# A change to a kernel

A Trainium2 kernel in raw Bass. Each change is traced through the code before it is run; then its result is given, and at the end why.

## The inputs

The reference program's inputs, by name, type and shape:

~~~text
L0_attn_inputs: float32 [8, 512, 256]
L0_attn_W_qkv: float32 [256, 4096]
L0_attn_W_out: float32 [2048, 256]
L0_ffn_alpha: float32 []
L0_ffn_w_gate: float32 [256, 8]
L0_ffn_b_gate: float32 [8]
L0_ffn_W1m: float32 [256, 1024]
L0_ffn_b1m: float32 [1024]
L0_ffn_W2m: float32 [1024, 256]
L0_ffn_b2m: float32 [256]
L0_ffn_W1e: float32 [8, 256, 1024]
L0_ffn_b1e: float32 [8, 1024]
L0_ffn_W2e: float32 [8, 1024, 256]
L0_ffn_b2e: float32 [8, 256]
L1_attn_W_write: float32 [256, 256]
L1_attn_W_read: float32 [256, 256]
L1_attn_decay: float32 [4]
L1_attn_log_alpha: float32 [4]
L1_ffn_g1: float32 [256]
L1_ffn_g2: float32 [256]
L1_ffn_wq: float32 [256, 256]
L1_ffn_wk: float32 [256, 64]
L1_ffn_wv: float32 [256, 64]
L1_ffn_wo: float32 [256, 256]
L1_ffn_gate: float32 [256, 4]
L1_ffn_w1: float32 [4, 256, 768]
L1_ffn_w2: float32 [4, 768, 256]
L1_ffn_w3: float32 [4, 256, 768]
~~~

## The kernel

This version passes the check below. Parts that the changes do not touch are left out, as marked.

~~~python
from contextlib import ExitStack
import concourse.bass as bass
import numpy as np
from concourse import mybir
F32 = mybir.dt.float32
F32R = mybir.dt.float32r
U32 = mybir.dt.uint32
ALU = mybir.AluOpType
ACT = mybir.ActivationFunctionType
AX = mybir.AxisListType
ds = bass.ds
P = 128
B, S, D = 8, 512, 256
# ... lines 14 to 25 left out
    def sem(name):
        held = ctx.enter_context(nc.semaphore(name))
        if spent is not None:
            spent.append(held)
        return held
# ... lines 31 to 36 left out
        sb, ps, sem = hold(ctx, nc, spent)
# ... lines 38 to 144 left out
        sb, ps, sem = hold(ctx, nc, spent)
# ... lines 146 to 215 left out
def network_phase(nc, x_dram, w1_all, w2_all, b1_all, b2_all, ident, rows, coef, xh_dram, xl_dram, acc, x1_dram,
                  spent):
    R = B * NF
    with ExitStack() as ctx:
        sb, ps, sem = hold(ctx, nc)
# ... lines 221 to 259 left out
        def _(sp):
# ... lines 261 to 270 left out
            def load_x(b, par):
                at = b * S
                for to, src in ((xh[par], xh_dram), (xl[par], xl_dram)):
                    sp.dma_start(to[:].bitcast(F32), src[:, :, ds(at, S)]).then_inc(x_loaded[par], 16)
# ... lines 275 to 476 left out
        sb, ps, sem = hold(ctx, nc, spent)
# ... lines 478 to 848 left out
        sb, ps, sem = hold(ctx, nc)
# ... lines 850 to 1098 left out
                    mix(b)
QH = 16
QD = D // QH
KV1 = 4
REP = QH // KV1
VP = 32
STEPS1 = KV1 * REP
PIECES = 3
WIDTH = 2 * S + S // 2
BLOCK_AT = [0, S + P, 2 * S, S]
M_ROW = 3 * QD
PROJ = {"q0": 0, "q1": P, "kk": 2 * P, "v": 3 * P}
PROJ_COLS = 3 * P + KV1 * QD
QUARTER = P // 4
def q_features():
    m, block, half, h, r = np.ix_(range(2), range(2), range(2), range(4), range(QD // 2))
    return (m * P + block * 64 + h * QD + half * (QD // 2) + r).reshape(-1)
def rope_tables():
    inv = (1.0 / 10000.0 ** (np.arange(0, QD, 2, dtype=np.float32) / np.float32(QD))).astype(np.float32)
    angle = (np.arange(S, dtype=np.float32)[:, None] * inv[None, :]).astype(np.float32)
    angle = np.concatenate([angle, angle], -1).T
    cos, sin = np.cos(angle).astype(np.float32), np.sin(angle).astype(np.float32)
    sin[:QD // 2] *= -1.0
    d = q_features()[0:P] % QD
    cos_q, sin_q = cos[d], sin[d]
    cos, sin = np.tile(cos, (P // QD, 1)), np.tile(sin, (P // QD, 1))
    k_table = np.concatenate([cos[:P // 2], sin[:P // 2]])
    return np.ascontiguousarray(np.stack([-0.25 * cos_q, -0.25 * sin_q, k_table], 1).astype(np.float32))
def spread_tables():
    table = np.zeros((P, 2, 4, P), np.float32)
    for n in range(4):
        for r in range(P):
            e, c, d = r // 64, r % 64 // QD, r % QD
            if c < 3:
                first = 64 * ((n // 2 + c // 2) % 2)
                table[first + QUARTER * (d // 8) + 8 * (2 * (n % 2) + e) + d % 8, 0, n, r] = 1.0
                table[(c % 2) * 64 + n * QD + d, 1, n, r] = 1.0
    return table
def attention_phase(nc, w_proj, w_out, g1, ropes, spreads, ident, y, r1, recip_dram):
    with ExitStack() as ctx:
        sb, ps, sem = hold(ctx, nc)
        wp = sb("aa_wp", [P, KT, PROJ_COLS])
        wo = sb("aa_wo", [P, 2, D])
        g1_sb = sb("aa_g1", [P, KT])
        rope = sb("aa_rope", [P, 3, S])
        spread = sb("aa_spread", [P, 2, 4, P], F32R)
        hidden = sb("aa_hidden", [P, S])
        xrT = sb("aa_xrT", [P, KT, S])
        turn1 = sb("aa_turn1", [P, 3, S])
        turn2 = sb("aa_turn2", [P, 3, S])
        xr = turn2[:, 0:2, :].rearrange("p a (i d) -> p (a i) d", d=D)
        ones = turn1[P // 2:P // 2 + QD, 2, :]
        minusT = turn2[P // 2:P // 2 + 2 * REP, 2, :]
        q_parts = sb("aa_q_parts", [P, 2, 2, S], F32R)
        kk = sb("aa_kk", [P, S], F32R)
        v = [sb(f"aa_v{i}", [P, TT, KV1, VP]) for i in range(2)]
        q_all = [sb(f"aa_q{i}", [P, QH // 2, S], F32R) for i in range(2)]
        k_all = [sb(f"aa_k{i}", [P, 2, KV1, S], F32R) for i in range(2)]
        pT = [sb(f"aa_pT{i}", [P, REP, WIDTH]) for i in range(2)]
        o_sb = sb("aa_o", [P, S])
        o_packed = [sb(f"aa_o_packed{i}", [P, S]) for i in range(2)]
        shares = sb("aa_shares", [P, S])
        oT = sb("aa_oT", [P, 2, S])
        nmax = sb("aa_nmax", [P, 2, TT, REP])
        minus = sb("aa_minus", [P, TT, REP, 2], F32R)
        totals = sb("aa_totals", [P, QD])
        recip = sb("aa_recip", [P, QD])
        late = sb("aa_late", [P, P], F32R)
        twice = sb("aa_twice", [P, 2, P], F32R)
        a_ps = [ps(f"aa_a_ps{i}") for i in range(2)]
        b_ps = [ps(f"aa_b_ps{i}") for i in range(3)]
        o_ps = ps("aa_o_ps")
        m_ps = [ps(f"aa_m_ps{i}") for i in range(2)]
        loaded = sem("aa_loaded")
        tables_loaded = sem("aa_tables_loaded")
        consts = sem("aa_consts")
        cleared = sem("aa_cleared")
        ones_placed = sem("aa_ones_placed")
        set_up = sem("aa_set_up")
        xr_made = sem("aa_xr_made")
        made = sem("aa_made")
        dve_out = sem("aa_dve_out")
        act_out = sem("aa_act_out")
        exchanged = sem("aa_exchanged")
        q_turned = sem("aa_q_turned")
        k_turned = sem("aa_k_turned")
        k_low = sem("aa_k_low")
        scored = sem("aa_scored")
        masked = sem("aa_masked")
        parted = sem("aa_parted")
        placed = sem("aa_placed")
        pieced = sem("aa_pieced")
        exped = sem("aa_exped")
        weighed = sem("aa_weighed")
        o_out = sem("aa_o_out")
        packed = sem("aa_packed")
        totals_in = sem("aa_totals_in")
        inverted = sem("aa_inverted")
        recip_out = sem("aa_recip_out")
        shares_in = sem("aa_shares_in")
        normed = sem("aa_normed")
# ... lines 1200 to 1208 stand in the diff
            at = (s, slot)
            if at in SAME:
                return n, SAME[at]
            if at in NEXT and n + 1 < B:
                return n + 1, NEXT[at]
            if at in BEFORE and n > 0:
                return n - 1, BEFORE[at]
            return None
        ORDER = [(0, name) for name in FIRST]
        for n in range(B):
            for s in range(STEPS1):
                ORDER.extend(job for job in (side_job(n, s, 0), side_job(n, s, 1)) if job)
        ORDER.extend((B - 1, name) for name in ("out0", "out1"))
        PLACE = {job: i for i, job in enumerate(ORDER)}
        BY_ACT = [name[0] in "Mkpqx" and name != "kk" for _, name in ORDER]
        def bank_of(n, name):
            return m_ps[PLACE[n, name] % 2]
        def made_by(n, name):
            return PLACE[n, name] + 1
        def out_by(i):
            return BY_ACT[0:i + 1].count(BY_ACT[i])
        def group_of(n, s):
            return n * KV1 + s // REP
        @block.sync
        def _(sp):
            for to, src in ((g1_sb, g1), (wp, w_proj.rearrange("(k p) n -> p k n", p=P))):
                sp.dma_start(to[:], src).then_inc(loaded, 16)
            sp.dma_start(rope[:], ropes).then_inc(tables_loaded, 16)
            sp.dma_start(pT[1][:].rearrange("p h c -> p (h c)")[:, 0:2 * S], spreads.rearrange("p a b c -> p (a b c)")).then_inc(tables_loaded, 16)
            sp.dma_start(wo[:], w_out).then_inc(tables_loaded, 16)
            sp.wait_ge(consts, 4)
            for i in range(2):
                for e in range(2):
                    at = 64 * e + M_ROW
                    for g in range(KV1):
                        sp.dma_start(k_all[i][at:at + QD, e, g, :].bitcast(F32), ones).then_inc(ones_placed, 16)
            def exchange(n, m):
                sp.wait_ge(act_out, out_by(PLACE[n, f"q{m}"]))
                for block in range(4):
                    to, of = QUARTER * block, QUARTER * (block ^ 1)
                    sp.dma_start(turn2[to:to + QUARTER, m, :], turn1[of:of + QUARTER, m, :]).then_inc(exchanged, 16)
            def place(G):
                n, g = divmod(G, KV1)
                sp.wait_ge(act_out, out_by(PLACE[n, f"M{g}"]))
                for h in range(REP):
                    at = 64 * (h % 2) + M_ROW
                    sp.dma_start(q_all[n % 2][at:at + 2, 2 * g + h // 2, :].bitcast(F32),
                                 minusT[2 * h:2 * h + 2, :]).then_inc(placed, 16)
            def pack(G):
                pair, low = G // 2, 64 * (G % 2)
                sp.wait_ge(o_out, G + 1)
                sp.dma_start(totals[:], o_sb[QD:P:VP, :].rearrange("h (j c) -> h j c", c=QD)).then_inc(totals_in, 16)
                if pair >= 2:
                    sp.wait_ge(normed, pair - 1)
                for h in range(REP):
                    at = low + QD * h
                    sp.dma_start(o_packed[pair % 2][at:at + QD, :], o_sb[VP * h:VP * h + QD, :]).then_inc(packed, 16)
            def spread_out(G):
                pair, low = G // 2, 64 * (G % 2)
                sp.wait_ge(inverted, G + 1)
                sp.dma_start(recip_dram[G % 2].rearrange("h (j c) -> (h j) c", c=QD), recip[:]).then_inc(recip_out, 16)
                sp.wait_ge(recip_out, 16 * (G + 1))
                if pair >= 1:
                    sp.wait_ge(normed, pair)
                sp.dma_start(shares[low:low + 64, :], recip_dram[G % 2].rearrange("(h a) c -> h a c", a=1)
                             .broadcast_to([REP, QD, S])).then_inc(shares_in, 16)
            exchange(0, 0)
            exchange(0, 1)
# ... lines 1277 to 1289 stand in the diff
            sp.wait_ge(ones_placed, 16 * 4 * KV1)
            sp.wait_ge(placed, 16 * REP * GROUPS)
            sp.wait_ge(totals_in, 16 * GROUPS)
            sp.wait_ge(packed, 16 * REP * GROUPS)
            sp.wait_ge(shares_in, 16 * GROUPS)
        @block.gpsimd
        def _(pool):
            pool.memset(hidden[:], 0.0).then_inc(consts, 1)
            pool.wait_ge(consts, 1)
            pool.memset(ones, 0.0).then_inc(consts, 1)
            pool.wait_ge(consts, 2)
            pool.memset(pT[0][:, :, 0:S], 0.0).then_inc(cleared, 1)
            pool.affine_select(out=hidden[:], in_=hidden[:], compare_op=ALU.is_ge, fill=BIG, base=S - P,
                               pattern=[[-1, S]], channel_multiplier=1).then_inc(consts, 1)
            pool.wait_ge(consts, 3)
            pool.memset(ones[0:2, :], 1.0).then_inc(consts, 1)
            pool.wait_ge(consts, 4)
            for i in range(2):
                for e in range(2):
                    pool.wait_ge(cleared, 2 * i + e + 1)
                    other = slice(64 - 64 * e, P - 64 * e)
                    pool.tensor_copy(k_all[i][other, e, :, :], pT[0][other, :, 0:S]).then_inc(cleared, 1)
            pool.wait_ge(cleared, 5)
            def turn_k(n):
                pool.wait_ge(dve_out, out_by(PLACE[n, "kk"]))
                low = slice(0, P // 2)
                pool.tensor_tensor(turn1[low, 2, :], turn1[low, 2, :], turn2[low, 2, :], ALU.add).then_inc(k_turned, 1)
                pool.wait_ge(k_turned, 2 * n + 1)
                pool.tensor_scalar(kk[low, :], turn1[low, 2, :], 1.0, 1.0, ALU.mult, ALU.mult).then_inc(k_turned, 1)
                pool.wait_ge(k_turned, 2 * n + 2)
            def turn_q(n, m):
                count = 14 * n + 7 * m
                low, high = slice(0, P // 2), slice(P // 2, P)
                pool.wait_ge(exchanged, 64 * (2 * n + m + 1))
                pool.tensor_tensor(turn1[:, m, :], turn1[:, m, :], rope[:, 0, :], ALU.mult).then_inc(q_turned, 1)
                pool.tensor_tensor(turn2[:, m, :], turn2[:, m, :], rope[:, 1, :], ALU.mult).then_inc(q_turned, 1)
                pool.wait_ge(q_turned, count + 2)
                pool.tensor_tensor(turn1[:, m, :], turn1[:, m, :], turn2[:, m, :], ALU.add).then_inc(q_turned, 1)
                pool.wait_ge(q_turned, count + 3)
                pool.tensor_scalar(q_parts[low, m, 0, :], turn1[low, m, :], 1.0, 1.0, ALU.mult, ALU.mult).then_inc(q_turned, 1)
                pool.tensor_scalar(q_parts[high, m, 1, :], turn1[high, m, :], 1.0, 1.0, ALU.mult, ALU.mult).then_inc(q_turned, 1)
                pool.wait_ge(q_turned, count + 5)
                pool.tensor_tensor(q_parts[high, m, 0, :], turn1[low, m, :], q_parts[low, m, 0, :].bitcast(F32), ALU.subtract)\
                    .then_inc(q_turned, 1)
                pool.wait_ge(q_turned, count + 6)
                pool.tensor_tensor(q_parts[low, m, 1, :], turn1[high, m, :], q_parts[high, m, 1, :].bitcast(F32), ALU.subtract)\
                    .then_inc(q_turned, 1)
                pool.wait_ge(q_turned, count + 7)
            turn_k(0)
            turn_q(0, 0)
            turn_q(0, 1)
            for n in range(1, B):
                turn_k(n)
                turn_q(n, 0)
                turn_q(n, 1)
        @block.scalar
        def _(act):
            def exps(n, s, piece):
                done = (n * STEPS1 + s) * PIECES + piece
                N = S if piece < 2 else S // 2
                if s % REP == 0 and piece == 0 and group_of(n, s) >= 2:
                    act.wait_ge(weighed, group_of(n, s) - 1)
                act.wait_ge(pieced, done + 1)
                act.activation(pT[group_of(n, s) % 2][:, s % REP, piece * S:piece * S + N], b_ps[done % 3][:, 0:N], ACT.Exp, scale=-1.0)\
                    .then_inc(exped, 1)
            def take_k(n, g):
                act.wait_ge(made, made_by(n, f"k{g}"))
                for e in range(2):
                    row = slice(64 * e, 64 * e + M_ROW)
                    ins = act.activation(k_all[n % 2][row, e, g, :], bank_of(n, f"k{g}")[row, :], ACT.Copy)
                ins.then_inc(act_out, 1)
            def take_q(n, i):
                act.wait_ge(made, made_by(n, f"p{i}"))
                act.activation(q_all[n % 2][:, i, :], bank_of(n, f"p{i}")[:], ACT.Copy).then_inc(act_out, 1)
            def take_x(n, k):
                act.wait_ge(made, made_by(n, f"x{k}"))
                act.activation(xrT[:, k, :], bank_of(n, f"x{k}")[:], ACT.Copy, scale=g1_sb[:, k:k + 1]).then_inc(act_out, 1)
            def take_raw(n, m):
                act.wait_ge(made, made_by(n, f"q{m}"))
                act.activation(turn1[:, m, :], bank_of(n, f"q{m}")[:], ACT.Copy).then_inc(act_out, 1)
            def take_minus(n, g):
                act.wait_ge(made, made_by(n, f"M{g}"))
                if n * KV1 + g > 0:
                    act.wait_ge(placed, 16 * REP * (n * KV1 + g))
                act.activation(minusT, bank_of(n, f"M{g}")[0:2 * REP, :], ACT.Copy).then_inc(act_out, 1)
            def take_o(G):
                act.wait_ge(weighed, G + 1)
                if G > 0:
                    act.wait_ge(packed, 16 * REP * G)
                    act.wait_ge(totals_in, 16 * G)
                act.activation(o_sb[:], o_ps[:], ACT.Copy).then_inc(o_out, 1)
            def take(job):
                if job and job[1][0] == "x":
                    take_x(job[0], int(job[1][1]))
                if job and job[1][0] == "q":
                    take_raw(job[0], int(job[1][1]))
                if job and job[1][0] == "M":
                    take_minus(job[0], int(job[1][1]))
                if job and job[1][0] == "k" and job[1] != "kk":
                    take_k(job[0], int(job[1][1]))
                if job and job[1][0] == "p":
                    take_q(job[0], int(job[1][1]))
            act.wait_ge(loaded, 32)
            for name in FIRST:
                take((0, name))
            late = None
            for n in range(B):
                for s in range(STEPS1):
                    G = group_of(n, s)
                    exps(n, s, 0)
                    take(late)
                    exps(n, s, 1)
                    take(side_job(n, s, 0))
                    exps(n, s, 2)
                    late = side_job(n, s, 1)
                    if s % REP == 2 and G > 0:
                        take_o(G - 1)
            take_o(GROUPS - 1)
        @block.vector
        def _(dve):
            low, high = slice(0, P // 2), slice(P // 2, P)
            def make_xr(n, i):
                if n > 0:
                    dve.wait_ge(q_turned, 14 * (n - 1) + 7 * (i // 2) + 7)
                dve.tensor_scalar(xr[:, i, :], y[:, n * TT + i, :], r1[:, n * TT + i:n * TT + i + 1], None, ALU.mult)\
                    .then_inc(xr_made, 1)
            def take_k(n):
                dve.wait_ge(made, made_by(n, "kk"))
                bank = bank_of(n, "kk")
                dve.tensor_tensor(turn1[low, 2, :], bank[low, :], rope[low, 2, :], ALU.mult)
                dve.tensor_tensor(turn2[low, 2, :], bank[high, :], rope[high, 2, :], ALU.mult).then_inc(dve_out, 1)
# ... lines 1421 to 1424 left out
            def low_k(n):
                dve.wait_ge(k_turned, 2 * n + 2)
                dve.tensor_tensor(kk[high, :], turn1[low, 2, :], kk[low, :].bitcast(F32), ALU.subtract).then_inc(k_low, 1)
            def take_out(n, half):
                dve.wait_ge(made, made_by(n, f"out{half}"))
                at = y[:, n * TT + 2 * half:n * TT + 2 * half + 2, :].rearrange("p i d -> p (i d)")
                dve.tensor_tensor(at, bank_of(n, f"out{half}")[:], at, ALU.add).then_inc(dve_out, 1)
            def mask(G, h, i):
                done = (G * REP + h) * TT + i
                N = (i + 1) * P
                dve.wait_ge(scored, done + 1)
                dve.tensor_tensor_reduce(out=a_ps[i % 2][:, 0:N], in0=a_ps[i % 2][:, 0:N], in1=hidden[:, S - N:S], scale=1.0,
                                         scalar=BIG, op0=ALU.add, op1=ALU.min, accum_out=nmax[:, G % 2, i, h:h + 1])\
                    .then_inc(masked, 1)
            def part(G):
                dve.wait_ge(masked, (G + 1) * REP * TT)
                if G > 0:
                    dve.wait_ge(made, made_by((G - 1) // KV1, f"M{(G - 1) % KV1}"))
                dve.tensor_scalar(minus[:, :, :, 0], nmax[:, G % 2], -1.0, None, ALU.mult).then_inc(parted, 1)
                dve.wait_ge(parted, 2 * G + 1)
                dve.scalar_tensor_tensor(out=minus[:, :, :, 1], in0=nmax[:, G % 2], scalar=-1.0,
                                         in1=minus[:, :, :, 0].bitcast(F32), op0=ALU.mult, op1=ALU.subtract)\
                    .then_inc(parted, 1)
            def invert(G):
                dve.wait_ge(totals_in, 16 * (G + 1))
                if G > 0:
                    dve.wait_ge(recip_out, 16 * G)
                dve.reciprocal(recip[:], totals[:]).then_inc(inverted, 1)
            def norm(pair):
                dve.wait_ge(packed, 32 * REP * (pair + 1))
                dve.wait_ge(shares_in, 32 * (pair + 1))
                if pair >= 2:
                    dve.wait_ge(made, made_by(pair // 2 - 1, "out1"))
                dve.tensor_tensor(oT[:, pair % 2, :], o_packed[pair % 2][:], shares[:], ALU.mult).then_inc(normed, 1)
            def take(job):
                if not job:
                    return
                n, name = job
                if name == "kk":
                    take_k(n)
                if name == "v":
                    take_v(n)
                if name[0:3] == "out":
                    take_out(n, int(name[3]))
            for i in range(TT):
                make_xr(0, i)
            for i in range(2):
                dve.memset(v[i][:], 1.0)
            dve.wait_ge(tables_loaded, 48)
            dve.tensor_copy(spread[:].rearrange("p a b c -> p (a b c)"), pT[1][:].rearrange("p h c -> p (h c)")[:, 0:2 * S]).then_inc(set_up, 1)
            for i in range(2):
                dve.tensor_copy(twice[:, i, :], ident[:]).then_inc(set_up, 1)
            take_k(0)
            low_k(0)
            dve.wait_ge(consts, 4)
            dve.tensor_copy(late[:], hidden[:, S - P:S]).then_inc(set_up, 1)
            for h in range(REP):
                for i in range(TT):
                    mask(0, h, i)
                if h == 0:
                    take((0, "v"))
            part(0)
            for h in range(REP):
                for i in range(TT):
                    mask(1, h, i)
            for i in range(TT):
                make_xr(1, i)
            for n in range(B):
                for s in range(STEPS1):
                    G, h = group_of(n, s), s % REP
                    if h == 0 and G + 1 < GROUPS:
                        part(G + 1)
                    if G + 2 < GROUPS:
                        for i in range(2):
                            mask(G + 2, h, i)
                    take(side_job(n, s, 0))
                    if h == 0 and G > 1:
                        invert(G - 2)
                    if h == 2 and G > 2 and G % 2 == 1:
                        norm((G - 3) // 2)
                    if G + 2 < GROUPS:
# ... lines 1506 to 1515 stand in the diff
            take_out(B - 1, 0)
            take_out(B - 1, 1)
        @block.tensor
        def _(pe):
            def bank_free(n, name):
                i = PLACE[n, name] - 2
                if i >= 0:
                    pe.wait_ge(act_out if BY_ACT[i] else dve_out, out_by(i))
            def turn_x(n, k):
                pe.wait_ge(xr_made, n * TT + TT)
                bank_free(n, f"x{k}")
                for i in range(TT):
                    ins = pe.transpose(bank_of(n, f"x{k}")[:, P * i:P * i + P], xr[:, i, P * k:P * k + P], ident[:])
                ins.then_inc(made, 1)
            def project(n, name):
                if name == "kk":
                    pe.wait_ge(act_out, out_by(PLACE[n, "x1"]))
                bank_free(n, name)
                for k in range(KT):
                    ins = pe.matmul(bank_of(n, name)[:], wp[:, k, PROJ[name]:PROJ[name] + P], xrT[:, k, :],
                                    start=(k == 0), stop=(k == KT - 1))
                ins.then_inc(made, 1)
            def project_v(n):
                bank_free(n, "v")
                W = KV1 * QD
                for i in range(TT):
                    for k in range(KT):
                        ins = pe.matmul(bank_of(n, "v")[:, i * W:i * W + W], xrT[:, k, i * P:i * P + P],
                                        wp[:, k, PROJ["v"]:PROJ["v"] + W], start=(k == 0), stop=(k == KT - 1))
                ins.then_inc(made, 1)
            def spread_k(n, g):
                bank_free(n, f"k{g}")
                pe.wait_ge(k_low, n + 1)
                pe.matmul(bank_of(n, f"k{g}")[:], spread[:, 1, g, :], kk[:], start=True, stop=True).then_inc(made, 1)
            def spread_q(n, i):
                bank_free(n, f"p{i}")
                m, pair_of = divmod(i, 4)
                pe.wait_ge(q_turned, 14 * n + 7 * m + 7)
                pe.matmul(bank_of(n, f"p{i}")[:], spread[:, 0, pair_of, :], q_parts[:, m, pair_of // 2, :], start=True, stop=True)\
                    .then_inc(made, 1)
            def turn_minus(n, g):
                bank_free(n, f"M{g}")
                pe.wait_ge(parted, 2 * (n * KV1 + g) + 2)
                for i in range(TT):
                    ins = pe.transpose(bank_of(n, f"M{g}")[0:2 * REP, i * P:i * P + P],
                                       minus[:, i].rearrange("p h c -> p (h c)").bitcast(F32), ident[:])
                ins.then_inc(made, 1)
            def project_out(n, half):
                pe.wait_ge(normed, 2 * n + 2)
                bank_free(n, f"out{half}")
                for i in range(2):
                    at = (2 * half + i) * P
                    for pair in range(2):
                        ins = pe.matmul(bank_of(n, f"out{half}")[:, i * D:i * D + D], oT[:, pair, at:at + P], wo[:, pair, :],
                                        start=(pair == 0), stop=(pair == 1))
                ins.then_inc(made, 1)
            def score(G, h, i):
                n, g = divmod(G, KV1)
                head = g * REP + h
                N = (i + 1) * P
                done = (G * REP + h) * TT + i
                if h == 0 and i == 0:
                    pe.wait_ge(act_out, out_by(max(PLACE[n, f"k{g}"], PLACE[n, f"p{2 * g}"])))
                if h == 2 and i == 0:
                    pe.wait_ge(act_out, out_by(PLACE[n, f"p{2 * g + 1}"]))
                if done >= 2:
                    pe.wait_ge(masked, done - 1)
                pe.matmul(a_ps[i % 2][:, 0:N], q_all[n % 2][:, head // 2, N - P:N], k_all[n % 2][:, head % 2, g, 0:N],
                          start=True, stop=True).then_inc(scored, 1)
            def piece(n, s, part):
                G, h = group_of(n, s), s % REP
                g, par = G % KV1, n % 2
                head = g * REP + h
                done = (n * STEPS1 + s) * PIECES + part
                if h == 0 and part == 0:
                    pe.wait_ge(placed, 16 * REP * (G + 1))
                if done >= 3:
                    pe.wait_ge(exped, done - 2)
                blocks = (((0, 0),), ((1, P), (3, 0)), ((2, 0),))[part]
                for k, at in blocks:
# ... lines 1596 to 1611 left out
            def side(job):
# ... lines 1613 to 1617 left out
                if name == "kk" or name[0] == "q":
# ... lines 1619 to 1621 left out
                if name[0] == "k" and name != "kk":
# ... lines 1623 to 1632 left out
            for name in ("kk", "q0"):
                side((0, name))
            pe.wait_ge(set_up, 1)
            for name in ("k0", "p0", "p1"):
# ... lines 1637 to 1639 left out
            for h in range(REP):
                for i in range(TT):
                    score(0, h, i)
                for name in (("v",), ("q1",), ("k1",), ("p2", "p3", "M0"))[h]:
                    side((0, name))
            for h in range(REP):
                for i in range(TT):
                    score(1, h, i)
                for name in (("k2",), ("k3", "p4"), ("p5",), ("p6", "p7"))[h]:
# ... lines 1649 to 1711 left out
def routing_phase(nc, g2, gate, tables, ident, y, w1, w3, w2, w13_raw, w2_raw, w_loaded, owner, places, shares, xg, got,
# ... lines 1713 to 1715 left out
    with ExitStack() as ctx:
        sb, ps, sem = hold(ctx, nc)
# ... lines 1718 to 1777 left out
        def _(sp):
# ... lines 1779 to 1782 left out
            for to in (rows_dram, acc_dram):
                sp.dma_start(to[T:T + SPARE].rearrange("(n p) d -> p n d", p=P), blank[:]).then_inc(stored, 16)
# ... lines 1785 to 1976 left out
def expert_phase(nc, w1, w3, w2, g2, w13_raw, w2_raw, w_loaded, ident, y, owner, places, shares, xg, got, rows_dram,
                 acc_dram, x1_dram, s_dram, out_dram):
    with ExitStack() as ctx:
        sb, ps, sem = hold(ctx, nc)
# ... lines 1981 to 2033 left out
        def _(sp):
            def load_sides(b):
                for to, at in zip(sides(b), (s_view[b], x_view[b])):
                    sp.dma_start(to, at).then_inc(side_loaded[b], 16)
# ... lines 2038 to 2315 left out
~~~

## The check

Each version is built for the chip and then run in the instruction-level simulator with its race detector on. The run must end, and the outputs must be finite and agree with the reference within bounds. A version can fail by a data race, a semaphore race, a deadlock, NaN or inf, wrong values, a read of memory that it has not written, or a refusal by the build. The simulator fills memory that was never written with NaN and refuses most reads of bytes that still belong to an earlier tile.

## Change 1, to the kernel above

~~~diff
--- before.py
+++ after.py
@@ -1200,9 +1200,9 @@
         block = ctx.enter_context(nc.Block())
         GROUPS = B * KV1
         FIRST = ["x0", "x1", "kk", "q0", "k0", "p0", "p1", "v", "q1", "k1", "p2", "p3", "M0", "k2", "k3", "p4", "p5", "p6", "p7"]
-        NEXT = {(0, 0): "x0", (0, 1): "x1", (1, 1): "kk", (2, 0): "q0", (4, 0): "k0", (3, 1): "v", (4, 1): "p0", (5, 1): "p1",
-                (6, 0): "k1", (7, 1): "p2", (9, 1): "p3", (10, 0): "q1", (10, 1): "k2", (11, 0): "k3", (12, 1): "p4",
-                (13, 0): "M0", (13, 1): "p5", (14, 0): "p6", (15, 0): "p7"}
+        NEXT = {(0, 0): "x0", (0, 1): "x1", (1, 1): "q0", (2, 0): "kk", (2, 1): "q1", (3, 1): "v", (4, 0): "k0",
+                (6, 1): "p0", (7, 1): "p1", (8, 1): "p2", (9, 1): "k1", (10, 0): "p3", (11, 0): "k2", (12, 0): "p4",
+                (12, 1): "k3", (13, 0): "M0", (13, 1): "p5", (14, 0): "p6", (15, 0): "p7"}
         SAME = {(1, 0): "M1", (5, 0): "M2", (9, 0): "M3"}
         BEFORE = {(7, 0): "out0", (8, 0): "out1"}
         def side_job(n, s, slot):
@@ -1277,13 +1277,16 @@
             place(0)
             place(1)
             exchange(1, 0)
+            exchange(1, 1)
             for G in range(GROUPS):
                 if G + 2 < GROUPS:
                     place(G + 2)
                 n, g = divmod(G + 1, KV1)
-                if g % 2 == 0 and n + 1 < B:
-                    exchange(n + 1, g // 2)
+                if g == 0 and n + 1 < B:
+                    exchange(n + 1, 0)
                 pack(G)
+                if g == 0 and n + 1 < B:
+                    exchange(n + 1, 1)
                 spread_out(G)
             sp.wait_ge(loaded, 32)
             sp.wait_ge(tables_loaded, 48)
@@ -1506,10 +1509,10 @@
                         for i in range(2, TT):
                             mask(G + 2, h, i)
                     take(side_job(n, s, 1))
-                    if s == 2 and n + 1 < B:
+                    if s == 3 and n + 1 < B:
                         low_k(n + 1)
-                    if s in (11, 12, 14, 15) and n + 2 < B:
-                        make_xr(n + 2, (11, 12, 14, 15).index(s))
+                    if s in (9, 10, 14, 15) and n + 2 < B:
+                        make_xr(n + 2, (9, 10, 14, 15).index(s))
             invert(GROUPS - 2)
             invert(GROUPS - 1)
             norm(GROUPS // 2 - 1)
~~~

### Trace

1. The hunks in order.
 - `NEXT`: q0 moves from (2,0) to (1,1), kk from (1,1) to (2,0), and q1 from (10,0) to (2,1). p0 to p4 and k1 to k3 also move. This touches `m_ps` parity, `made`, `act_out` and `dve_out` counts.
 - Sync queue: `exchange(1, 1)` moves before the G loop. Inside the loop both exchanges of batch n+1 fall at `g == 0`, around `pack(G)`. This touches `turn1`, `turn2` and `exchanged`.
 - Vector: `low_k(n + 1)` moves to s=3. `make_xr(n + 2, ...)` moves to s=9, 10, 14, 15. This touches `kk` and `xr` (an alias of `turn2[:, 0:2]`).

2. Is the job table complete and collision-free? The new `NEXT` holds x0, x1, q0, kk, q1, v, k0, p0, p1, p2, k1, p3, k2, p4, k3, M0, p5, p6, p7: 19 names, as many as `FIRST`. No key meets `SAME` (1,0), (5,0), (9,0) or `BEFORE` (7,0), (8,0). `PLACE`, `BY_ACT` and the counts derive from the same walk. ACT takes slot 0 in its own step and slot 1 as `late` in the next step before that step's slot 0, so its order equals `ORDER`. The table holds.

3. Does q0 now read `xrT` too early? `project` waits for x1's copy only `if name == "kk"`, and q0 now precedes kk. The local order is x0, x1, M1, q0, kk, q1. `bank_free(n, "q0")` waits for place minus 2, which is x1, an ACT job, so its `act_out` count covers both copies into `xrT`. That wait closes the question. For q1, place minus 2 is q0; for kk it is M1. Each bank is drained before reuse.

4. Are k and q operands ready for the scores? Scores run two groups ahead: group g=0 of n+1 is masked from s=8. It needs k0 (4,0), p0 (6,1), and p1 (7,1) by s=10. Group 1 from s=12 needs k1 (9,1), p2 (8,1), and p3 (10,0) by s=14. Group 2 at the next s=0 needs k2 (11,0), p4 (12,0), then p5 (13,1). Group 3 at the next s=4 needs k3 (12,1), p6, p7. `score` waits on `max(PLACE[k], PLACE[p])`, so the reversed p2/k1 and p4/k3 orders are covered. The PE weighting lines are left out, but these jobs do not add a wait there.

5. The K path: kk is taken by Vector at s=2 slot 0, then Pool runs `turn_k`, then `low_k` at s=3 waits `k_turned >= 2n+2`, and k0 at (4,0) waits `k_low`. The last reader of the old `kk` is k3 at (12,1) of the preceding step batch, earlier on PE than the new kk projection. No cycle and no overwrite.

6. The `xr` alias: `make_xr(n+2, 0..1)` at s=9, 10 waits `q_turned >= 14(n+1)+7`, the end of `turn_q(n+1, 0)`. At s=14, 15 it waits for +14, the end of `turn_q(n+1, 1)`. For n=0 both exchanges are issued before the G loop. For n=1 `exchange(2,1)` stands after `pack(3)`, which needs `o_out >= 4`, from `take_o(3)` at s=2. Vector reaches s=14 much later. Overwriting `turn2[:, m]` by `exchange(n, m)` follows q{m}, which PE issues after the transposes that read `xr`. Those orders close.

7. Can Sync's in-order queue deadlock? Preloop: q0 and q1 of batch 1 come from ACT at s=2 and s=3, and neither needs a later Sync command; placed for G=1 (s=4) is already issued. At G=3: place(5) needs M1 at s=1 of n=1, exchange(2,0) needs q0, pack(3) needs s=2, exchange(2,1) needs q1 taken at s=3, and `spread_out(3)` needs `inverted >= 4` at s=4. G=4 follows with M2 at s=5. The order is monotone. The last pair is at G=23, for batch 7; the total is 16 exchanges, 1024 increments. No hang is found.

8. `q_parts` and `turn1` reuse: `turn_q(n+1, 0)` overwrites what p3 of batch n read, and q0 of n+1 is later on PE. `turn_q(n+1, 1)` overwrites what p7 of n read, again earlier than q1. ACT's rewrite of `turn1[:, m]` follows p0 and p4 of the old batch, whose matmuls waited for `q_turned`. Closed.

9. Who may meet the waits on `exchanged`? Pool is its only waiter: `pool.wait_ge(exchanged, 64 * (2 * n + m + 1))`. Each exchange issues four DMAs of 16. Before the change, batch 0 had p0 before q1 in `FIRST`: `spread_q` waits `q_turned >= 7`, which Pool posts only after passing 64, so `exchange(0,1)` is ordered after that wait. In the old table p0 (4,1) also preceded q1 (10,0). Thus the old second exchange was always issued after Pool had passed the first wait.

10. The same test on the new table, batch 1. Pool waits for 192 in `turn_q(1, 0)`. Exchanges of batch 0 left 128; exchange(1,0) adds 64 to reach 192, and exchange(1,1) adds 64 more to reach 256. The second is issued once `act_out` covers q1 at (2,1). That PE projection waits on q0's ACT copy through `bank_free`; PE's p0 now stands at (6,1), after it. `kk` depends on Pool nowhere, and `low_k` waits only on `turn_k`, which precedes Pool's exchanged wait. `exchange` itself waits only on `act_out`. Nothing orders the second exchange after the wait for 192.

11. Could Sync's queue order close it? The Trainium skill's DMA page says completion is not FIFO per issuing engine, and that two in-flight DMAs sharing one semaphore can fill each other's count, leaving parts of the earlier data stale. So 192 can be met with, for example, 60 increments of exchange(1,0) and 4 of exchange(1,1), while a quarter-block of `turn2[:, 0]` is still landing.

12. Does `pack(G)` between the pair help in the loop? At G=3 Pool waits for 320 and exchange(2,1) lifts the sum toward 384. `pack(3)` waits `o_out` and possibly `normed`, whose chains come from weighting and norms of earlier groups, not from Pool passing 320. The ambiguity repeats for batches 2 to 7. Reads of `turn2[:, 0]` by Pool's multiply would then also be unordered with the DMA, a consequence of the same wait.

13. Forecast: job order, banks, `xrT`, `kk` and queue progress all hold. The fault is the wait on `exchanged` that increments of two unordered exchanges can meet, first at 192. It is a semaphore race in the program's ordering whatever the timing; the stale `turn2` read follows from it, so the semaphore race ranks first.

Verdict before the run: it fails with a semaphore race (chance of passing: 13 in 100).

### Result

The version failed with a semaphore race.

~~~text
SemaphoreRace: Pool (I-7049) waits for semaphore $212 aa_exchanged >= 192, which can be met by SP (I-6386) (incremented it to 144), SP (I-6387) (incremented it to 160), SP (I-6388) (incremented it to 176), SP (I-6389) (incremented it to 192) and also by SP (I-6387) (incremented it to 160), SP (I-6388) (incremented it to 176), SP (I-6389) (incremented it to 192), SP (I-6391) (incremented it to 208): on hardware the wait may pass after either.
~~~

## Trying a fix

Step 10 found it: I-7049 is the wait for 192 in `turn_q(1, 0)`, I-6386 to I-6389 are `exchange(1, 0)`, and I-6391 belongs to `exchange(1, 1)`. The repair must give each `m` its own count; restoring the old issue order would undo the change.

~~~diff
--- before.py
+++ after.py
@@ -1180,5 +1180,5 @@
         dve_out = sem("aa_dve_out")
         act_out = sem("aa_act_out")
-        exchanged = sem("aa_exchanged")
+        exchanged = [sem(f"aa_exchanged{i}") for i in range(2)]
         q_turned = sem("aa_q_turned")
         k_turned = sem("aa_k_turned")
@@ -1247,5 +1247,5 @@
                 for block in range(4):
                     to, of = QUARTER * block, QUARTER * (block ^ 1)
-                    sp.dma_start(turn2[to:to + QUARTER, m, :], turn1[of:of + QUARTER, m, :]).then_inc(exchanged, 16)
+                    sp.dma_start(turn2[to:to + QUARTER, m, :], turn1[of:of + QUARTER, m, :]).then_inc(exchanged[m], 16)
             def place(G):
                 n, g = divmod(G, KV1)
@@ -1324,5 +1324,5 @@
                 count = 14 * n + 7 * m
                 low, high = slice(0, P // 2), slice(P // 2, P)
-                pool.wait_ge(exchanged, 64 * (2 * n + m + 1))
+                pool.wait_ge(exchanged[m], 64 * (n + 1))
                 pool.tensor_tensor(turn1[:, m, :], turn1[:, m, :], rope[:, 0, :], ALU.mult).then_inc(q_turned, 1)
                 pool.tensor_tensor(turn2[:, m, :], turn2[:, m, :], rope[:, 1, :], ALU.mult).then_inc(q_turned, 1)
~~~

Each wait now counts one `m`. The next batch's exchange follows q{m}, which PE issues after p0 or p4 of the old batch; those wait for `q_turned`, hence after Pool's wait. Each count ends at 512. One extra semaphore is needed; `$212` with 17 names declared after it likely leaves room. A left-out use of `exchanged` or a second race hidden by the moved jobs remains the main risk. Chance of passing: 86 in 100.

The patched version passed the check.

The run confirms that the patched version raises no semaphore race and gives agreeing outputs; it was not run on a chip. The patch cures the fault: each `m` has its own count, and both early exchanges may still be in flight together. Separate counts were not the only repair, as the fix's word "must" has it: a wait on Sync for the first exchange's full count before the second is issued would also have kept the new job order, but it would have kept the two from being in flight together. It gives up only one semaphore, and no hunk of the change is undone. The forecast guesses that left-out lines leave room for it and do not use `exchanged`; the run bears this out.

## Why change 1 failed

The rule comes from the Trainium skill's DMA page: two unordered transfers in flight on one semaphore can fill each other's count. Before the change q1 stood at (10, 0), after p0 at (4, 1). `spread_q` made PE wait for `q_turned` at `14 * n + 7`, which Pool posts after its wait, so the second exchange came later.

A chip could be harmed too: Pool could multiply `turn2[:, 0, :]` before it had landed. Not run on a chip.

The trace in hindsight. Steps 9 and 10 decided it: the old p0-before-q1 order was identified as the protection, and its loss left the wait for 192 open. The message bears out step 11: both sets of increments that it lists come from SP, so queue order on Sync does not close the race. One clause of step 10 is wrong: `kk` of batch 1 does depend on Pool, because x0 and x1 need `make_xr(1, i)`, which waits for `q_turned` >= 7 and 14. Pool posts those counts in batch 0, before its wait for 192, so the conclusion of step 10 stands. Step 4 on the weighting code, and steps 7 and 12 on what feeds `weighed`, rested on left-out lines; the patched version's pass shows that no deadlock lies there. The repetition in batches 2 to 7 is not shown by the message; the printed waits support it.

To carry over. When a reordering of jobs lets a second DMA group be issued earlier on a semaphore it shares with the first, check that something still orders its increments after the waiter's wait, or after the increments that the wait counts; queue order on the issuing engine does not. Where neither holds, give each group its own semaphore.
